# A change to a kernel

A Trainium2 kernel in Tile for eight cores. Each change is traced through the code before it is run; then its result is given, and at the end why.

## The inputs

From the reference program:

~~~python
kernel_name = 'mk_macaron_d1_jaxref_r4_59a067'
~~~

The reference program's inputs, by name, type and shape, before any split over the cores:

~~~text
L0_attn_x: bfloat16 [4, 2048, 256]
L0_attn_Wq: bfloat16 [256, 256]
L0_attn_Wk: bfloat16 [256, 256]
L0_attn_Wv: bfloat16 [256, 256]
L0_attn_Wproj: bfloat16 [256, 256]
L0_attn_lq1: bfloat16 [16]
L0_attn_lk1: bfloat16 [16]
L0_attn_lq2: bfloat16 [16]
L0_attn_lk2: bfloat16 [16]
L0_ffn_w_gate: bfloat16 [704, 256]
L0_ffn_w_up: bfloat16 [704, 256]
L0_ffn_w_down: bfloat16 [256, 704]
~~~

## The kernel

This version passes the check below.

~~~python
import math
import numpy as np
import concourse.bass as bass
import concourse.tile as tile
from concourse import mybir
F32 = mybir.dt.float32
BF = mybir.dt.bfloat16
I32 = mybir.dt.int32
I16 = mybir.dt.int16
ACT = mybir.ActivationFunctionType
OP = mybir.AluOpType
AX = mybir.AxisListType
LAMBDA_INIT = 0.8 - 0.6 * math.exp(-0.3 * 4)
RMS_EPS = float(np.finfo(np.float32).eps)
LN_EPS = 1e-5
GROUPS = [list(range(8))]
def input_shard_spec():
    return {
        "L0_attn_x": (("core_a", "core_b"), None, None),
        "L0_attn_Wq": ("hbm", None),
        "L0_attn_Wk": ("hbm", None),
        "L0_attn_Wv": ("hbm", None),
        "L0_ffn_w_down": (("core_a", "core_b", "hbm"), None),
    }
def kernel(tc, ins, outs):
    nc = tc.nc
    V, S, G, PE = nc.vector, nc.scalar, nc.gpsimd, nc.tensor
    x_in = ins["L0_attn_x"]
    out = outs[0]
    cst = tc.sbuf_pool(name="cst", bufs=1)
    wk = tc.sbuf_pool(name="wk", bufs=2)
    pp = tc.sbuf_pool(name="pp", bufs=6)
    ps_st = tc.psum_pool(name="ps_st", bufs=2)
    ps_pv = tc.psum_pool(name="ps_pv", bufs=2)
    ps_mm = tc.psum_pool(name="ps_mm", bufs=2)
    evp = tc.sbuf_pool(name="evp", bufs=2)
    with cst as cst, evp as evp, wk as wk, pp as pp, ps_st as ps_st, ps_pv as ps_pv, ps_mm as ps_mm:
        sp_pid = nc.sync.partition_id()
        pe_pid = nc.tensor.partition_id()
        sp_half = sp_pid % 2
        pe_half = pe_pid % 2
        pe_b = pe_pid // 2
        ident = cst.tile([128, 128], BF, name="ident")
        G.memset(ident[:], 0.0)
        G.affine_select(out=ident[:], in_=ident[:], compare_op=OP.not_equal, fill=1.0, base=0,
                        pattern=[[-1, 128]], channel_multiplier=1)
        cmask = cst.tile([128, 128], BF, name="cmask")
        G.memset(cmask[:], 1.0)
        G.affine_select(out=cmask[:], in_=cmask[:], compare_op=OP.is_ge, fill=0.0, base=0,
                        pattern=[[1, 128]], channel_multiplier=-1)
        inv = 1.0 / 10000.0 ** (np.arange(0, 16, 2, dtype=np.float32) / 16)
        fr = np.outer(np.arange(2048, dtype=np.float32), inv)
        c8, s8 = np.cos(fr), np.sin(fr)
        tab = np.concatenate([c8, c8, s8, -s8], axis=1).astype(np.float32)
        tab = tab.reshape(16, 128, 32).transpose(1, 0, 2).reshape(128, 16 * 32)
        sm = np.zeros((128, 2), np.float32)
        sm[(np.arange(128) // 16) % 2 == 0, 0] = 1.0
        sm[(np.arange(128) // 16) % 2 == 1, 1] = 1.0
        tab_d = nc.inline_tensor(np.ascontiguousarray(tab), name="rope_tab")
        sm_d = nc.inline_tensor(sm, name="slot_mask")
        rtab = cst.tile([128, 16, 32], BF, name="rtab")
        smask = cst.tile([128, 2], F32, name="smask")
        xo = []
        for c in range(4):
            t = cst.tile([128, 2, 256], BF, name=f"xo{c}")
            xo.append(t)
        wz = cst.tile([128, 704], BF, name="wz")
        V.memset(wz[:], 0.0)
        wg = ins["L0_ffn_w_gate"].rearrange("(b j) c -> b j c", j=16)
        wu = ins["L0_ffn_w_up"].rearrange("(b j) c -> b j c", j=16)
        for jj in range(2):
            nc.sync.dma_start(out=wz[jj * 44:(jj + 1) * 44, 0:256].unsqueeze(1), in_=wg[:, bass.ds(sp_pid * 2 + jj, 1), :])
            nc.sync.dma_start(out=wz[jj * 44:(jj + 1) * 44, 256:512].unsqueeze(1), in_=wu[:, bass.ds(sp_pid * 2 + jj, 1), :])
        nc.sync.dma_start(out=wz[96:128, :], in_=ins["L0_ffn_w_down"][:, :])
        for c in range(4):
            nc.sync.dma_start(
                out=xo[c][:],
                in_=x_in[0, bass.ds(sp_half * 256 + 512 * c, 256), :].rearrange("(t p) f -> p t f", p=128))
        wqkv = cst.tile([128, 3, 256], BF, name="wqkv")
        for i, n in enumerate(("L0_attn_Wq", "L0_attn_Wk")):
            src = ins[n][:, :].rearrange("(s g d) c -> s g d c", s=2, g=4)
            for s in range(2):
                for g in range(4):
                    p0 = 32 * g + 16 * s
                    S.dma_start(out=wqkv[p0:p0 + 16, i, :], in_=src[s, g])
        S.dma_start(out=wqkv[:, 2, :], in_=ins["L0_attn_Wv"][:, :])
        wpr = cst.tile([128, 2, 256], BF, name="wpr")
        S.dma_start(out=wpr[:], in_=ins["L0_attn_Wproj"][:, :].rearrange("(o p) c -> p o c", p=128))
        lqk = cst.tile([128, 4, 16], BF, name="lqk")
        for i, n in enumerate(("L0_attn_lq1", "L0_attn_lk1", "L0_attn_lq2", "L0_attn_lk2")):
            S.dma_start(out=lqk[:, i, :], in_=ins[n][:].unsqueeze(0).to_broadcast([128, 16]))
        G.dma_start(out=rtab[:].rearrange("p a b -> p (a b)"), in_=tab_d[:, :])
        G.dma_start(out=smask[:], in_=sm_d[:, :])
        def rsqrt(x, shape, tag, post=None):
            y = wk.tile(shape, F32, name=f"nr_y{tag}")
            a = wk.tile(shape, F32, name=f"nr_a{tag}")
            yi = y[:].bitcast(I32)
            V.tensor_scalar(yi, x.bitcast(I32), 1, None, op0=OP.logical_shift_right)
            V.tensor_scalar(yi, yi, -1.0, float(0x5F3759DF), op0=OP.mult, op1=OP.add)
            for it in range(2):
                V.tensor_tensor(a[:], y[:], y[:], op=OP.mult)
                V.scalar_tensor_tensor(a[:], a[:], -0.5, x, op0=OP.mult, op1=OP.mult)
                V.scalar_tensor_tensor(y[:], a[:], 1.5, y[:], op0=OP.add, op1=OP.mult)
            if post is not None:
                V.tensor_scalar(y[:], y[:], post, None, op0=OP.mult)
            return y
        def layernorm_stats(srcs, tag):
            T = len(srcs)
            st = wk.tile([128, T, 6], F32, name=f"ln_st{tag}")
            mv = wk.tile([128, T, 2], F32, name=f"ln_mv{tag}")
            ve = wk.tile([128, T], F32, name=f"ln_ve{tag}")
            for t in range(T):
                V.bn_stats(st[:, t, :], srcs[t])
                V.bn_aggr(mv[:, t, :], st[:, t, :])
            V.tensor_scalar(ve[:], mv[:, :, 1], LN_EPS, None, op0=OP.add)
            return mv, rsqrt(ve[:], [128, T], tag)
        def quant(h, T, nb, tag, floor):
            sh = [128, T, 16, nb]
            ab = wk.tile(sh, BF, name=f"q_ab{tag}")
            V.tensor_scalar(ab[:].bitcast(I16), h.bitcast(I16), 0x7FFF, None, op0=OP.bitwise_and)
            for w in (8, 4, 2, 1):
                V.tensor_tensor(ab[:, :, 0:w, :], ab[:, :, 0:w, :], ab[:, :, w:2 * w, :], op=OP.max)
            sc = wk.tile([128, T, nb], F32, name=f"q_sc{tag}")
            rs = wk.tile([128, T, nb], F32, name=f"q_rs{tag}")
            scb = wk.tile([128, T, 1, nb], BF, name=f"q_scb{tag}")
            rsb = wk.tile([128, T, 1, nb], BF, name=f"q_rsb{tag}")
            V.tensor_scalar(sc[:], ab[:, :, 0, :], 1.0 / 6.0, floor, op0=OP.mult, op1=OP.max)
            V.reciprocal(rs[:], sc[:])
            V.tensor_copy(scb[:, :, 0, :], sc[:])
            V.tensor_copy(rsb[:, :, 0, :], rs[:])
            e = wk.tile(sh, BF, name=f"q_e{tag}")
            V.tensor_tensor(h, h, rsb[:].to_broadcast(sh), op=OP.mult)
            V.tensor_scalar(e[:].bitcast(I16), h.bitcast(I16), 0x7F80, None, op0=OP.bitwise_and)
            V.tensor_scalar(e[:], e[:], 1.0, 96.0, op0=OP.max, op1=OP.mult)
            V.tensor_tensor(h, h, e[:], op=OP.add)
            V.tensor_tensor(h, h, e[:], op=OP.subtract)
            V.tensor_tensor(h, h, scb[:].to_broadcast(sh), op=OP.mult)
        wv3 = wz[:].rearrange("p (b j) -> p b j", j=16)
        wam = cst.tile([128, 44], F32, name="wam")
        wsc = cst.tile([128, 44], F32, name="wsc")
        wrs = cst.tile([128, 44], F32, name="wrs")
        wxn = cst.tile([128, 44, 16], F32, name="wxn")
        wm = cst.tile([128, 44, 16], F32, name="wm")
        V.tensor_reduce(wam[:], wv3, axis=AX.X, op=OP.max, apply_absolute_value=True)
        V.tensor_scalar(wsc[:], wam[:], 1.0 / 6.0, 1e-12, op0=OP.mult, op1=OP.max)
        V.reciprocal(wrs[:], wsc[:])
        V.tensor_scalar(wrs[:], wrs[:], 1.0 - 2.0 ** -22, None, op0=OP.mult)
        V.tensor_tensor(wxn[:], wv3, wrs[:].unsqueeze(2).to_broadcast([128, 44, 16]), op=OP.mult)
        V.tensor_scalar(wm[:].bitcast(I32), wxn[:].bitcast(I32), 0x7F800000, None, op0=OP.bitwise_and)
        V.tensor_scalar(wm[:], wm[:], 1.0, 1.5 * 2 ** 22, op0=OP.max, op1=OP.mult)
        V.tensor_tensor(wxn[:], wxn[:], wm[:], op=OP.add)
        V.tensor_tensor(wxn[:], wxn[:], wm[:], op=OP.subtract)
        wgu = cst.tile([128, 2, 16, 16], BF, name="wgu")
        wdn = cst.tile([128, 16, 44], BF, name="wdn")
        for gu in range(2):
            V.tensor_tensor(wgu[:, gu].rearrange("p j b -> p b j"), wxn[:, gu * 16:(gu + 1) * 16, :],
                            wsc[:, gu * 16:(gu + 1) * 16].unsqueeze(2).to_broadcast([128, 16, 16]), op=OP.mult)
        V.tensor_tensor(wdn[96:128].rearrange("p j b -> p b j"), wxn[96:128],
                        wsc[96:128].unsqueeze(2).to_broadcast([32, 44, 16]), op=OP.mult)
        wloc = cst.tile([128, 544], BF, name="wloc")
        wall = cst.tile([128, 8, 544], BF, name="wall")
        G.memset(wloc[:], 0.0)
        pt = ps_mm.tile([128, 2, 2, 88], BF, name="mm")
        for kt in range(2):
            for gu in range(2):
                PE.transpose(pt[:, kt, gu, :], wgu[0:88, gu, 8 * kt:8 * kt + 8, :].rearrange("p j b -> p (j b)"), ident[0:88, 0:88])
        S.copy(wloc[:, 0:352], pt[:].rearrange("p a b c -> p (a b c)"))
        pt = ps_mm.tile([128, 6, 32], BF, name="mm")
        wdf = wdn[96:128].rearrange("p j b -> p (j b)")
        for kt in range(6):
            n = 128 if kt < 5 else 64
            PE.transpose(pt[0:n, kt, :], wdf[:, kt * 128:kt * 128 + n], ident[96:128, 96:128])
        S.copy(wloc[:, 352:512], pt[:, 0:5, :].rearrange("p a b -> p (a b)"))
        S.copy(wloc[0:64, 512:544], pt[0:64, 5, :])
        def bcast(dst, src):
            with tc.collective(replica_groups=GROUPS, shared_outs=[dst[:]], sems=1) as cc:
                inc = cc.remote_dma_broadcast_einops(dst[:], src[:], remote_sem=cc.sems[0], repeat="R p f -> S p R f")
                cc.wait_inc(cc.sems[0], inc, acquire=[dst[:]])
        bcast(wall, wloc)
        wT = cst.tile([128, 2, 384], BF, name="wT")
        wpT = cst.tile([128, 2, 256], BF, name="wpT")
        def attn_weights():
            for ct in range(2):
                pt = ps_mm.tile([128, 3, 128], BF, name="mm")
                for i in range(3):
                    PE.transpose(pt[:, i, :], wqkv[:, i, ct * 128:(ct + 1) * 128], ident[:])
                S.copy(wT[:, ct, 0:256], pt[:, 0:2, :].rearrange("p a b -> p (a b)"))
                vs = wk.tile([128, 4], F32, name="vs")
                vf = wk.tile([128, 4, 32], F32, name="vf")
                V.tensor_copy(vf[:], pt[:, 2, :].rearrange("p (h e) -> p h e", e=32))
                V.tensor_reduce(vs[:], vf[:], axis=AX.X, op=OP.add)
                V.tensor_scalar(vs[:], vs[:], 1.0 / 32.0, None, op0=OP.mult)
                V.tensor_tensor(wT[:, ct, 256:384].rearrange("p (h e) -> p h e", e=32), vf[:],
                                vs[:].unsqueeze(2).to_broadcast([128, 4, 32]), op=OP.subtract)
            for ct in range(2):
                pt = ps_mm.tile([128, 2, 128], BF, name="mm")
                for o in range(2):
                    PE.transpose(pt[:, o, :], wpr[:, o, ct * 128:(ct + 1) * 128], ident[:])
                S.copy(wpT[:, ct, :], pt[:].rearrange("p a b -> p (a b)"))
        lam = cst.tile([128, 1], F32, name="lam")
        def lam_calc():
            lp = cst.tile([128, 2, 16], F32, name="lp")
            ls = cst.tile([128, 2], F32, name="ls")
            lv = lqk[:].rearrange("p (a b) d -> p a b d", b=2)
            V.tensor_tensor(lp[:], lv[:, :, 0, :], lv[:, :, 1, :], op=OP.mult)
            V.tensor_reduce(ls[:], lp[:], axis=AX.X, op=OP.add)
            S.activation(ls[:], ls[:], ACT.Exp)
            V.tensor_tensor(lam[:], ls[:, 0:1], ls[:, 1:2], op=OP.subtract)
            V.tensor_scalar(lam[:], lam[:], LAMBDA_INIT, None, op0=OP.add)
        def ffn(srcs, emit_out, tag):
            mv, rstd = layernorm_stats(srcs, "f")
            xq = wk.tile([128, 2, 16, 16], BF, name="xq")
            for t in range(2):
                V.tensor_scalar(xq[:, t], srcs[t].rearrange("p (b j) -> p j b", j=16),
                                mv[:, t, 0:1], rstd[:, t:t + 1], op0=OP.subtract, op1=OP.mult)
            quant(xq[:], 2, 16, "x", 1e-12)
            xqT = wk.tile([128, 2, 256], BF, name="xqT")
            pt = ps_mm.tile([128, 2, 256], BF, name="mm")
            xf = xq[:].rearrange("p t j b -> p t (j b)")
            for t in range(2):
                for kt in range(2):
                    PE.transpose(pt[:, kt, t * 128:(t + 1) * 128], xf[:, t, kt * 128:(kt + 1) * 128], ident[:])
            V.tensor_copy(xqT[:], pt[:])
            for t in range(2):
                h = wk.tile([128, 16, 44], BF, name="h")
                hf = h[:].rearrange("p j b -> p (j b)")
                for pc in range(2):
                    pg = ps_mm.tile([128, 352], F32, name="mm")
                    pu = ps_mm.tile([128, 352], F32, name="mm")
                    for gu, pt in ((0, pg), (1, pu)):
                        for kt in range(2):
                            o = kt * 176 + gu * 88
                            PE.matmul(pt[:], xqT[:, kt, t * 128:(t + 1) * 128], wall[:, 4 * pc:4 * pc + 4, o:o + 88],
                                      start=(kt == 0), stop=(kt == 1))
                    th = wk.tile([128, 352], BF, name="th")
                    S.activation(th[:], pg[:], ACT.Tanh, scale=0.5)
                    V.scalar_tensor_tensor(th[:], th[:], 1.0, pg[:], op0=OP.add, op1=OP.mult)
                    V.tensor_tensor(hf[:, pc * 352:(pc + 1) * 352], th[:], pu[:], op=OP.mult)
                quant(h[:].unsqueeze(1), 1, 44, "h", 2e-12)
                pt = ps_mm.tile([128, 6, 128], BF, name="mm")
                hT = wk.tile([128, 6, 128], BF, name="hT")
                for kt in range(6):
                    n = 128 if kt < 5 else 64
                    PE.transpose(pt[0:n, kt, :], hf[:, kt * 128:kt * 128 + n], ident[:])
                V.tensor_copy(hT[:, 0:5, :], pt[:, 0:5, :])
                V.tensor_copy(hT[0:64, 5, :], pt[0:64, 5, :])
                py = ps_mm.tile([128, 256], F32, name="mm")
                for kt in range(6):
                    n = 128 if kt < 5 else 64
                    PE.matmul(py[:], hT[0:n, kt, :], wall[0:n, :, 352 + kt * 32:352 + kt * 32 + 32],
                              start=(kt == 0), stop=(kt == 5))
                emit_out(t, py)
        x1 = [cst.tile([128, 2, 256], F32, name=f"x1_{c}") for c in range(4)]
        ev1 = {}
        ev2 = {}
        ev3 = {}
        def ffn1(c):
            def emit(t, py):
                V.scalar_tensor_tensor(x1[c][:, t, :], py[:], 0.25, xo[c][:, t, :], op0=OP.mult, op1=OP.add)
            ffn([xo[c][:, t, :] for t in range(2)], emit, "1")
            mv, rstd = layernorm_stats([x1[c][:, t, :] for t in range(2)], "a")
            xn = wk.tile([128, 2, 256], BF, name="xn")
            mine = wk.tile([128, 512], BF, name="mine1")
            pt = ps_mm.tile([128, 2, 256], BF, name="mm")
            for t in range(2):
                V.tensor_scalar(xn[:, t, :], x1[c][:, t, :], mv[:, t, 0:1], rstd[:, t:t + 1], op0=OP.subtract, op1=OP.mult)
                for ct in range(2):
                    PE.transpose(pt[:, ct, t * 128:(t + 1) * 128], xn[:, t, ct * 128:(ct + 1) * 128], ident[:])
            V.tensor_copy(mine[:], pt[:].rearrange("p a b -> p (a b)"))
            ev1[c] = evp.tile([128, 8, 512], BF, name="ev1")
            bcast(ev1[c], mine)
        qT = [cst.tile([128, 512], BF, name=f"qT{c}") for c in range(4)]
        kT = [[cst.tile([128, 512], BF, name=f"kT{c}_{s}") for s in range(2)] for c in range(4)]
        va = [cst.tile([128, 4, 4, 33], BF, name=f"va{c}") for c in range(4)]
        def qkv(c):
            G.memset(va[c][:, :, :, 32:33], 1.0)
            qk = wk.tile([128, 4, 16, 16], BF, name="qk")
            for rt in range(4):
                pq = ps_mm.tile([128, 384], F32, name="mm")
                for ct in range(2):
                    o = ct * 256 + (rt % 2) * 128
                    PE.matmul(pq[:], ev1[c][:, bass.ds(pe_b * 2 + rt // 2, 1), o:o + 128].rearrange("p a b -> p (a b)"),
                              wT[:, ct, :], start=(ct == 0), stop=(ct == 1))
                V.tensor_copy(qk[:, rt].rearrange("p m d -> p (m d)"), pq[:, 0:256])
                V.tensor_copy(va[c][:, rt, :, 0:32], pq[:, 256:384].rearrange("p (h e) -> p h e", e=32))
            sq = wk.tile([128, 4, 16, 16], BF, name="sq")
            ss = wk.tile([128, 64], F32, name="ss")
            V.tensor_tensor(sq[:], qk[:], qk[:], op=OP.mult)
            V.tensor_reduce(ss[:].rearrange("p (a b) -> p a b", b=16), sq[:], axis=AX.X, op=OP.add)
            V.tensor_scalar(ss[:], ss[:], 1.0 / 16.0, RMS_EPS, op0=OP.mult, op1=OP.add)
            r = rsqrt(ss[:], [128, 64], "qk")
            fl = "p t m d -> p (t m) d"
            qn = wk.tile([128, 4, 16, 16], BF, name="qn")
            t2 = wk.tile([128, 4, 16, 16], BF, name="t2")
            V.tensor_tensor(qn[:].rearrange(fl), qk[:].rearrange(fl), r[:].unsqueeze(2).to_broadcast([128, 64, 16]), op=OP.mult)
            tb = rtab[:, 4 * c:4 * c + 4, :].unsqueeze(2)
            G.tensor_tensor(t2[:, :, :, 0:8], qn[:, :, :, 8:16], tb[:, :, :, 16:24].to_broadcast([128, 4, 16, 8]), op=OP.mult)
            G.tensor_tensor(t2[:, :, :, 8:16], qn[:, :, :, 0:8], tb[:, :, :, 24:32].to_broadcast([128, 4, 16, 8]), op=OP.mult)
            G.tensor_tensor(qk[:], qn[:], tb[:, :, :, 0:16].to_broadcast([128, 4, 16, 16]), op=OP.mult)
            G.tensor_tensor(qk[:], qk[:], t2[:], op=OP.add)
            for i in range(2):
                pt = ps_mm.tile([128, 512], BF, name="mm")
                for rt in range(4):
                    PE.transpose(pt[:, rt * 128:(rt + 1) * 128], qk[:, rt, i * 8:(i + 1) * 8, :].rearrange("p m d -> p (m d)"), ident[:])
                if i == 0:
                    V.tensor_copy(qT[c][:], pt[:])
                else:
                    for s in range(2):
                        V.tensor_scalar(kT[c][s][:], pt[:], smask[:, s:s + 1], None, op0=OP.mult)
        def attn(c):
            oc = wk.tile([128, 4, 4, 32], F32, name="oc")
            dd = wk.tile([128, 4, 4], F32, name="dd")
            for h in range(4):
                s = h // 2
                pv = ps_pv.tile([128, 4, 2, 33], F32, name="pv")
                groups = [[(kb, 0, 512, 0)] for kb in range(4 * c)]
                groups += [[(4 * c, 0, 512, 0)], [(4 * c + 1, 0, 384, 128), (4 * c + 3, 384, 128, 384)], [(4 * c + 2, 0, 256, 256)]]
                n_pv = sum(2 * (w // 128) for g in groups for (_, _, w, _) in g)
                done = 0
                for gr in groups:
                    st = ps_st.tile([128, 2, 512], F32, name="st")
                    W = sum(w for (_, _, w, _) in gr)
                    for (kb, co, w, q0) in gr:
                        for i in range(2):
                            g = 32 * (2 * (h % 2) + i)
                            PE.matmul(st[:, i, co:co + w], kT[kb // 4][s][g:g + 32, (kb % 4) * 128:(kb % 4 + 1) * 128],
                                      qT[c][g:g + 32, q0:q0 + w], start=True, stop=True)
                    p = pp.tile([128, 2, 512], BF, name="p")
                    S.activation(p[:, :, 0:W], st[:, :, 0:W], ACT.Exp, scale=0.25)
                    for (kb, co, w, q0) in gr:
                        if kb >= 4 * c:
                            G.tensor_tensor(p[:, :, co:co + 128], p[:, :, co:co + 128],
                                            cmask[:].unsqueeze(1).to_broadcast([128, 2, 128]), op=OP.mult)
                    for (kb, co, w, q0) in gr:
                        for i in range(2):
                            for tt in range(w // 128):
                                t = q0 // 128 + tt
                                PE.matmul(pv[:, t, i, :], p[:, i, co + tt * 128:co + (tt + 1) * 128], va[kb // 4][:, kb % 4, h, :],
                                          start=(done == 0), stop=(done == n_pv - 1))
                                done += 1
                ov = wk.tile([128, 4, 2, 33], F32, name="ov")
                V.tensor_copy(ov[:], pv[:])
                dl = wk.tile([128, 4, 1], F32, name="dl")
                tb_ = wk.tile([128, 4, 32], F32, name="tb")
                V.tensor_scalar(dl[:], ov[:, :, 0, 32:33], lam[:, 0:1], None, op0=OP.mult)
                V.tensor_tensor(dd[:, :, h:h + 1], ov[:, :, 0, 32:33], ov[:, :, 1, 32:33], op=OP.mult)
                V.tensor_tensor(oc[:, :, h, :], ov[:, :, 0, 0:32], ov[:, :, 1, 32:33].to_broadcast([128, 4, 32]), op=OP.mult)
                V.tensor_tensor(tb_[:], ov[:, :, 1, 0:32], dl[:].to_broadcast([128, 4, 32]), op=OP.mult)
                V.tensor_tensor(oc[:, :, h, :], oc[:, :, h, :], tb_[:], op=OP.subtract)
            osq = wk.tile([128, 16, 32], F32, name="osq")
            ovr = wk.tile([128, 16], F32, name="ovr")
            ocf = oc[:].rearrange("p t h e -> p (t h) e")
            ddf = dd[:].rearrange("p t h -> p (t h)")
            V.tensor_tensor(osq[:], ocf, ocf, op=OP.mult)
            V.tensor_reduce(ovr[:], osq[:], axis=AX.X, op=OP.add)
            V.tensor_tensor(ddf, ddf, ddf, op=OP.mult)
            V.tensor_scalar(ddf, ddf, 32.0 * LN_EPS, None, op0=OP.mult)
            V.tensor_tensor(ovr[:], ovr[:], ddf, op=OP.add)
            r = rsqrt(ovr[:], [128, 16], "o", post=math.sqrt(32.0) * (1.0 - LAMBDA_INIT))
            on = wk.tile([128, 16, 32], BF, name="on")
            V.tensor_tensor(on[:], ocf, r[:].unsqueeze(2).to_broadcast([128, 16, 32]), op=OP.mult)
            mine = wk.tile([128, 512], BF, name="mine2")
            pt = ps_mm.tile([128, 512], BF, name="mm")
            for t in range(4):
                PE.transpose(pt[:, t * 128:(t + 1) * 128], on[:, 4 * t:4 * t + 4, :].rearrange("p h e -> p (h e)"), ident[:])
            V.tensor_copy(mine[:], pt[:])
            ev2[c] = evp.tile([128, 8, 512], BF, name="ev2")
            bcast(ev2[c], mine)
        def ffn2(c):
            x2 = wk.tile([128, 2, 256], F32, name="x2")
            for t in range(2):
                py = ps_mm.tile([128, 256], F32, name="mm")
                for hh in range(2):
                    PE.matmul(py[:], ev2[c][:, bass.ds(pe_b * 2 + hh, 1), bass.ds(pe_half * 256 + t * 128, 128)].rearrange("p a b -> p (a b)"),
                              wpT[:, hh, :], start=(hh == 0), stop=(hh == 1))
                V.tensor_tensor(x2[:, t, :], x1[c][:, t, :], py[:], op=OP.add)
            fo = wk.tile([128, 512], BF, name="fo")
            def emit(t, py):
                V.scalar_tensor_tensor(fo[:, t * 256:(t + 1) * 256], py[:], 0.25, x2[:, t, :], op0=OP.mult, op1=OP.add)
            ffn([x2[:, t, :] for t in range(2)], emit, "2")
            ev3[c] = evp.tile([128, 8, 512], BF, name="ev3")
            bcast(ev3[c], fo)
            ov = out[:, :, :].rearrange("b (c h t p) f -> c b h p t f", c=4, h=2, t=2)
            for b in range(4):
                for h in range(2):
                    nc.sync.dma_start(out=ov[c, b, h], in_=ev3[c][:, 2 * b + h, :].rearrange("p (t f) -> p t f", t=2))
        ffn1(0)
        attn_weights()
        lam_calc()
        qkv(0)
        ffn1(1)
        qkv(1)
        attn(0)
        ffn1(2)
        qkv(2)
        attn(1)
        ffn2(0)
        ffn1(3)
        qkv(3)
        attn(2)
        ffn2(1)
        attn(3)
        ffn2(2)
        ffn2(3)
~~~

## The check

Each version is built for the chip and then run in the instruction-level simulator with its race detector on. The run must end, and the outputs must be finite and agree with the reference within bounds. A version can fail by a data race, a semaphore race, a deadlock, NaN or inf, wrong values, a read of memory that it has not written, or a refusal by the build. The simulator fills memory that was never written with NaN and refuses most reads of bytes that still belong to an earlier tile. Tile gives a tile its slot at its first write; tiles of one tag take their slots in the order in which the code first writes them, while other ready work may be reordered; a deadlock over slots is found when the kernel is built.

## Change 1, to the kernel above

~~~diff
--- before.py
+++ after.py
@@ -7,6 +7,7 @@
 BF = mybir.dt.bfloat16
 I32 = mybir.dt.int32
 I16 = mybir.dt.int16
+F16 = mybir.dt.float16
 ACT = mybir.ActivationFunctionType
 OP = mybir.AluOpType
 AX = mybir.AxisListType
@@ -31,8 +32,8 @@
     wk = tc.sbuf_pool(name="wk", bufs=2)
     pp = tc.sbuf_pool(name="pp", bufs=6)
     ps_st = tc.psum_pool(name="ps_st", bufs=2)
-    ps_pv = tc.psum_pool(name="ps_pv", bufs=2)
-    ps_mm = tc.psum_pool(name="ps_mm", bufs=2)
+    ps_pv = tc.psum_pool(name="ps_pv", bufs=1)
+    ps_mm = tc.psum_pool(name="ps_mm", bufs=3)
     evp = tc.sbuf_pool(name="evp", bufs=2)
     with cst as cst, evp as evp, wk as wk, pp as pp, ps_st as ps_st, ps_pv as ps_pv, ps_mm as ps_mm:
         sp_pid = nc.sync.partition_id()
@@ -44,22 +45,19 @@
         G.memset(ident[:], 0.0)
         G.affine_select(out=ident[:], in_=ident[:], compare_op=OP.not_equal, fill=1.0, base=0,
                         pattern=[[-1, 128]], channel_multiplier=1)
-        cmask = cst.tile([128, 128], BF, name="cmask")
-        G.memset(cmask[:], 1.0)
-        G.affine_select(out=cmask[:], in_=cmask[:], compare_op=OP.is_ge, fill=0.0, base=0,
-                        pattern=[[1, 128]], channel_multiplier=-1)
+        qkr = []
+        for i in range(2):
+            t = cst.tile([128, 4, 2, 8, 32], BF, name=f"qkr{i}")
+            qkr.append(t)
+            G.memset(t[:, :, :, :, 16:32], 0.0)
+            G.memset(t[:, :, 1, :, 16:17], 1.0)
         inv = 1.0 / 10000.0 ** (np.arange(0, 16, 2, dtype=np.float32) / 16)
         fr = np.outer(np.arange(2048, dtype=np.float32), inv)
         c8, s8 = np.cos(fr), np.sin(fr)
         tab = np.concatenate([c8, c8, s8, -s8], axis=1).astype(np.float32)
         tab = tab.reshape(16, 128, 32).transpose(1, 0, 2).reshape(128, 16 * 32)
-        sm = np.zeros((128, 2), np.float32)
-        sm[(np.arange(128) // 16) % 2 == 0, 0] = 1.0
-        sm[(np.arange(128) // 16) % 2 == 1, 1] = 1.0
         tab_d = nc.inline_tensor(np.ascontiguousarray(tab), name="rope_tab")
-        sm_d = nc.inline_tensor(sm, name="slot_mask")
         rtab = cst.tile([128, 16, 32], BF, name="rtab")
-        smask = cst.tile([128, 2], F32, name="smask")
         xo = []
         for c in range(4):
             t = cst.tile([128, 2, 256], BF, name=f"xo{c}")
@@ -78,11 +76,7 @@
                 in_=x_in[0, bass.ds(sp_half * 256 + 512 * c, 256), :].rearrange("(t p) f -> p t f", p=128))
         wqkv = cst.tile([128, 3, 256], BF, name="wqkv")
         for i, n in enumerate(("L0_attn_Wq", "L0_attn_Wk")):
-            src = ins[n][:, :].rearrange("(s g d) c -> s g d c", s=2, g=4)
-            for s in range(2):
-                for g in range(4):
-                    p0 = 32 * g + 16 * s
-                    S.dma_start(out=wqkv[p0:p0 + 16, i, :], in_=src[s, g])
+            S.dma_start(out=wqkv[:, i, :], in_=ins[n][:, :])
         S.dma_start(out=wqkv[:, 2, :], in_=ins["L0_attn_Wv"][:, :])
         wpr = cst.tile([128, 2, 256], BF, name="wpr")
         S.dma_start(out=wpr[:], in_=ins["L0_attn_Wproj"][:, :].rearrange("(o p) c -> p o c", p=128))
@@ -90,7 +84,6 @@
         for i, n in enumerate(("L0_attn_lq1", "L0_attn_lk1", "L0_attn_lq2", "L0_attn_lk2")):
             S.dma_start(out=lqk[:, i, :], in_=ins[n][:].unsqueeze(0).to_broadcast([128, 16]))
         G.dma_start(out=rtab[:].rearrange("p a b -> p (a b)"), in_=tab_d[:, :])
-        G.dma_start(out=smask[:], in_=sm_d[:, :])
         def rsqrt(x, shape, tag, post=None):
             y = wk.tile(shape, F32, name=f"nr_y{tag}")
             a = wk.tile(shape, F32, name=f"nr_a{tag}")
@@ -116,40 +109,31 @@
             return mv, rsqrt(ve[:], [128, T], tag)
         def quant(h, T, nb, tag, floor):
             sh = [128, T, 16, nb]
-            ab = wk.tile(sh, BF, name=f"q_ab{tag}")
-            V.tensor_scalar(ab[:].bitcast(I16), h.bitcast(I16), 0x7FFF, None, op0=OP.bitwise_and)
-            for w in (8, 4, 2, 1):
-                V.tensor_tensor(ab[:, :, 0:w, :], ab[:, :, 0:w, :], ab[:, :, w:2 * w, :], op=OP.max)
-            sc = wk.tile([128, T, nb], F32, name=f"q_sc{tag}")
-            rs = wk.tile([128, T, nb], F32, name=f"q_rs{tag}")
-            scb = wk.tile([128, T, 1, nb], BF, name=f"q_scb{tag}")
-            rsb = wk.tile([128, T, 1, nb], BF, name=f"q_rsb{tag}")
-            V.tensor_scalar(sc[:], ab[:, :, 0, :], 1.0 / 6.0, floor, op0=OP.mult, op1=OP.max)
-            V.reciprocal(rs[:], sc[:])
-            V.tensor_copy(scb[:, :, 0, :], sc[:])
-            V.tensor_copy(rsb[:, :, 0, :], rs[:])
-            e = wk.tile(sh, BF, name=f"q_e{tag}")
-            V.tensor_tensor(h, h, rsb[:].to_broadcast(sh), op=OP.mult)
-            V.tensor_scalar(e[:].bitcast(I16), h.bitcast(I16), 0x7F80, None, op0=OP.bitwise_and)
-            V.tensor_scalar(e[:], e[:], 1.0, 96.0, op0=OP.max, op1=OP.mult)
-            V.tensor_tensor(h, h, e[:], op=OP.add)
-            V.tensor_tensor(h, h, e[:], op=OP.subtract)
-            V.tensor_tensor(h, h, scb[:].to_broadcast(sh), op=OP.mult)
+            am = wk.tile([128, T, nb], F32, name=f"q_am{tag}")
+            sc = wk.tile([128, T, 1, nb], BF, name=f"q_sc{tag}")
+            rs = wk.tile([128, T, 1, nb], BF, name=f"q_rs{tag}")
+            xn = wk.tile(sh, F16, name=f"q_xn{tag}")
+            V.tensor_reduce(am[:], h.rearrange("p t j b -> p t b j"), axis=AX.X, op=OP.max, apply_absolute_value=True)
+            V.tensor_scalar(sc[:, :, 0, :], am[:], 2.0 ** 14 / 6.0, floor * 2.0 ** 14, op0=OP.mult, op1=OP.max)
+            with nc.allow_low_precision(reason="block scale in bf16"):
+                V.reciprocal(rs[:], sc[:])
+            V.tensor_tensor(xn[:], h, rs[:].to_broadcast(sh), op=OP.mult)
+            xi = xn[:].bitcast(I16)
+            V.tensor_scalar(xi, xi, 255, None, op0=OP.add)
+            V.tensor_scalar(xi, xi, -512, None, op0=OP.bitwise_and)
+            V.tensor_tensor(h, xn[:], sc[:].to_broadcast(sh), op=OP.mult)
         wv3 = wz[:].rearrange("p (b j) -> p b j", j=16)
         wam = cst.tile([128, 44], F32, name="wam")
         wsc = cst.tile([128, 44], F32, name="wsc")
         wrs = cst.tile([128, 44], F32, name="wrs")
-        wxn = cst.tile([128, 44, 16], F32, name="wxn")
-        wm = cst.tile([128, 44, 16], F32, name="wm")
+        wxn = cst.tile([128, 44, 16], F16, name="wxn")
         V.tensor_reduce(wam[:], wv3, axis=AX.X, op=OP.max, apply_absolute_value=True)
-        V.tensor_scalar(wsc[:], wam[:], 1.0 / 6.0, 1e-12, op0=OP.mult, op1=OP.max)
+        V.tensor_scalar(wsc[:], wam[:], 2.0 ** 14 / 6.0, 1e-12 * 2.0 ** 14, op0=OP.mult, op1=OP.max)
         V.reciprocal(wrs[:], wsc[:])
-        V.tensor_scalar(wrs[:], wrs[:], 1.0 - 2.0 ** -22, None, op0=OP.mult)
         V.tensor_tensor(wxn[:], wv3, wrs[:].unsqueeze(2).to_broadcast([128, 44, 16]), op=OP.mult)
-        V.tensor_scalar(wm[:].bitcast(I32), wxn[:].bitcast(I32), 0x7F800000, None, op0=OP.bitwise_and)
-        V.tensor_scalar(wm[:], wm[:], 1.0, 1.5 * 2 ** 22, op0=OP.max, op1=OP.mult)
-        V.tensor_tensor(wxn[:], wxn[:], wm[:], op=OP.add)
-        V.tensor_tensor(wxn[:], wxn[:], wm[:], op=OP.subtract)
+        wxi = wxn[:].bitcast(I16)
+        V.tensor_scalar(wxi, wxi, 255, None, op0=OP.add)
+        V.tensor_scalar(wxi, wxi, -512, None, op0=OP.bitwise_and)
         wgu = cst.tile([128, 2, 16, 16], BF, name="wgu")
         wdn = cst.tile([128, 16, 44], BF, name="wdn")
         for gu in range(2):
@@ -207,11 +191,16 @@
             S.activation(ls[:], ls[:], ACT.Exp)
             V.tensor_tensor(lam[:], ls[:, 0:1], ls[:, 1:2], op=OP.subtract)
             V.tensor_scalar(lam[:], lam[:], LAMBDA_INIT, None, op0=OP.add)
-        def ffn(srcs, emit_out, tag):
+        def evac(onact, dst, src):
+            if onact:
+                S.copy(dst, src)
+            else:
+                V.tensor_copy(dst, src)
+        def ffn(srcs, emit_out, onact, wide, silu):
             mv, rstd = layernorm_stats(srcs, "f")
             xq = wk.tile([128, 2, 16, 16], BF, name="xq")
             for t in range(2):
-                V.tensor_scalar(xq[:, t], srcs[t].rearrange("p (b j) -> p j b", j=16),
+                (V if wide else G).tensor_scalar(xq[:, t], srcs[t].rearrange("p (b j) -> p j b", j=16),
                                 mv[:, t, 0:1], rstd[:, t:t + 1], op0=OP.subtract, op1=OP.mult)
             quant(xq[:], 2, 16, "x", 1e-12)
             xqT = wk.tile([128, 2, 256], BF, name="xqT")
@@ -220,60 +209,68 @@
             for t in range(2):
                 for kt in range(2):
                     PE.transpose(pt[:, kt, t * 128:(t + 1) * 128], xf[:, t, kt * 128:(kt + 1) * 128], ident[:])
-            V.tensor_copy(xqT[:], pt[:])
+            evac(onact, xqT[:], pt[:])
             for t in range(2):
                 h = wk.tile([128, 16, 44], BF, name="h")
                 hf = h[:].rearrange("p j b -> p (j b)")
                 for pc in range(2):
-                    pg = ps_mm.tile([128, 352], F32, name="mm")
-                    pu = ps_mm.tile([128, 352], F32, name="mm")
+                    if wide:
+                        pgu = ps_st.tile([128, 2, 512], F32, name="st")
+                        pg, pu = pgu[:, 0, 0:352], pgu[:, 1, 0:352]
+                    else:
+                        pg = ps_mm.tile([128, 352], F32, name="mm")[:]
+                        pu = ps_mm.tile([128, 352], F32, name="mm")[:]
                     for gu, pt in ((0, pg), (1, pu)):
                         for kt in range(2):
                             o = kt * 176 + gu * 88
-                            PE.matmul(pt[:], xqT[:, kt, t * 128:(t + 1) * 128], wall[:, 4 * pc:4 * pc + 4, o:o + 88],
+                            PE.matmul(pt, xqT[:, kt, t * 128:(t + 1) * 128], wall[:, 4 * pc:4 * pc + 4, o:o + 88],
                                       start=(kt == 0), stop=(kt == 1))
                     th = wk.tile([128, 352], BF, name="th")
-                    S.activation(th[:], pg[:], ACT.Tanh, scale=0.5)
-                    V.scalar_tensor_tensor(th[:], th[:], 1.0, pg[:], op0=OP.add, op1=OP.mult)
-                    V.tensor_tensor(hf[:, pc * 352:(pc + 1) * 352], th[:], pu[:], op=OP.mult)
-                quant(h[:].unsqueeze(1), 1, 44, "h", 2e-12)
+                    if silu:
+                        S.activation(th[:], pg, ACT.Silu)
+                    else:
+                        S.activation(th[:], pg, ACT.Tanh, scale=0.5)
+                        V.scalar_tensor_tensor(th[:], th[:], 1.0, pg, op0=OP.add, op1=OP.mult)
+                    V.tensor_tensor(hf[:, pc * 352:(pc + 1) * 352], th[:], pu, op=OP.mult)
+                quant(h[:].unsqueeze(1), 1, 44, "h", 1e-12 if silu else 2e-12)
                 pt = ps_mm.tile([128, 6, 128], BF, name="mm")
                 hT = wk.tile([128, 6, 128], BF, name="hT")
                 for kt in range(6):
                     n = 128 if kt < 5 else 64
                     PE.transpose(pt[0:n, kt, :], hf[:, kt * 128:kt * 128 + n], ident[:])
-                V.tensor_copy(hT[:, 0:5, :], pt[:, 0:5, :])
-                V.tensor_copy(hT[0:64, 5, :], pt[0:64, 5, :])
+                evac(onact, hT[:, 0:5, :], pt[:, 0:5, :])
+                evac(onact, hT[0:64, 5, :], pt[0:64, 5, :])
                 py = ps_mm.tile([128, 256], F32, name="mm")
                 for kt in range(6):
                     n = 128 if kt < 5 else 64
                     PE.matmul(py[:], hT[0:n, kt, :], wall[0:n, :, 352 + kt * 32:352 + kt * 32 + 32],
                               start=(kt == 0), stop=(kt == 5))
-                emit_out(t, py)
+                emit_out(t, py, 0.5 if silu else 0.25)
         x1 = [cst.tile([128, 2, 256], F32, name=f"x1_{c}") for c in range(4)]
         ev1 = {}
         ev2 = {}
         ev3 = {}
         def ffn1(c):
-            def emit(t, py):
-                V.scalar_tensor_tensor(x1[c][:, t, :], py[:], 0.25, xo[c][:, t, :], op0=OP.mult, op1=OP.add)
-            ffn([xo[c][:, t, :] for t in range(2)], emit, "1")
+            def emit(t, py, f):
+                V.scalar_tensor_tensor(x1[c][:, t, :], py[:], f, xo[c][:, t, :], op0=OP.mult, op1=OP.add)
+            ffn([xo[c][:, t, :] for t in range(2)], emit, c < 3, c == 0, c == 0)
             mv, rstd = layernorm_stats([x1[c][:, t, :] for t in range(2)], "a")
             xn = wk.tile([128, 2, 256], BF, name="xn")
             mine = wk.tile([128, 512], BF, name="mine1")
             pt = ps_mm.tile([128, 2, 256], BF, name="mm")
             for t in range(2):
-                V.tensor_scalar(xn[:, t, :], x1[c][:, t, :], mv[:, t, 0:1], rstd[:, t:t + 1], op0=OP.subtract, op1=OP.mult)
+                (V if c == 0 else G).tensor_scalar(xn[:, t, :], x1[c][:, t, :], mv[:, t, 0:1], rstd[:, t:t + 1], op0=OP.subtract, op1=OP.mult)
                 for ct in range(2):
                     PE.transpose(pt[:, ct, t * 128:(t + 1) * 128], xn[:, t, ct * 128:(ct + 1) * 128], ident[:])
-            V.tensor_copy(mine[:], pt[:].rearrange("p a b -> p (a b)"))
+            evac(c < 3, mine[:], pt[:].rearrange("p a b -> p (a b)"))
             ev1[c] = evp.tile([128, 8, 512], BF, name="ev1")
             bcast(ev1[c], mine)
-        qT = [cst.tile([128, 512], BF, name=f"qT{c}") for c in range(4)]
-        kT = [[cst.tile([128, 512], BF, name=f"kT{c}_{s}") for s in range(2)] for c in range(4)]
+        qT = [cst.tile([128, 2, 512], BF, name=f"qT{c}") for c in range(4)]
+        kT = [cst.tile([128, 2, 512], BF, name=f"kT{c}") for c in range(4)]
         va = [cst.tile([128, 4, 4, 33], BF, name=f"va{c}") for c in range(4)]
+        for c in range(4):
+            G.memset(va[c][:, :, :, 32:33], 1.0)
         def qkv(c):
-            G.memset(va[c][:, :, :, 32:33], 1.0)
             qk = wk.tile([128, 4, 16, 16], BF, name="qk")
             for rt in range(4):
                 pq = ps_mm.tile([128, 384], F32, name="mm")
@@ -282,7 +279,7 @@
                     PE.matmul(pq[:], ev1[c][:, bass.ds(pe_b * 2 + rt // 2, 1), o:o + 128].rearrange("p a b -> p (a b)"),
                               wT[:, ct, :], start=(ct == 0), stop=(ct == 1))
                 V.tensor_copy(qk[:, rt].rearrange("p m d -> p (m d)"), pq[:, 0:256])
-                V.tensor_copy(va[c][:, rt, :, 0:32], pq[:, 256:384].rearrange("p (h e) -> p h e", e=32))
+                evac(c < 2, va[c][:, rt, :, 0:32], pq[:, 256:384].rearrange("p (h e) -> p h e", e=32))
             sq = wk.tile([128, 4, 16, 16], BF, name="sq")
             ss = wk.tile([128, 64], F32, name="ss")
             V.tensor_tensor(sq[:], qk[:], qk[:], op=OP.mult)
@@ -294,27 +291,27 @@
             t2 = wk.tile([128, 4, 16, 16], BF, name="t2")
             V.tensor_tensor(qn[:].rearrange(fl), qk[:].rearrange(fl), r[:].unsqueeze(2).to_broadcast([128, 64, 16]), op=OP.mult)
             tb = rtab[:, 4 * c:4 * c + 4, :].unsqueeze(2)
-            G.tensor_tensor(t2[:, :, :, 0:8], qn[:, :, :, 8:16], tb[:, :, :, 16:24].to_broadcast([128, 4, 16, 8]), op=OP.mult)
-            G.tensor_tensor(t2[:, :, :, 8:16], qn[:, :, :, 0:8], tb[:, :, :, 24:32].to_broadcast([128, 4, 16, 8]), op=OP.mult)
-            G.tensor_tensor(qk[:], qn[:], tb[:, :, :, 0:16].to_broadcast([128, 4, 16, 16]), op=OP.mult)
-            G.tensor_tensor(qk[:], qk[:], t2[:], op=OP.add)
+            E = V if c == 0 else G
+            E.tensor_tensor(t2[:, :, :, 0:8], qn[:, :, :, 8:16], tb[:, :, :, 16:24].to_broadcast([128, 4, 16, 8]), op=OP.mult)
+            E.tensor_tensor(t2[:, :, :, 8:16], qn[:, :, :, 0:8], tb[:, :, :, 24:32].to_broadcast([128, 4, 16, 8]), op=OP.mult)
+            E.tensor_tensor(qk[:], qn[:], tb[:, :, :, 0:16].to_broadcast([128, 4, 16, 16]), op=OP.mult)
+            qr = qkr[c % 2]
+            E.tensor_tensor(qr[:].rearrange("p t i m d -> p t (i m) d")[:, :, :, 0:16], qk[:], t2[:], op=OP.add)
             for i in range(2):
-                pt = ps_mm.tile([128, 512], BF, name="mm")
-                for rt in range(4):
-                    PE.transpose(pt[:, rt * 128:(rt + 1) * 128], qk[:, rt, i * 8:(i + 1) * 8, :].rearrange("p m d -> p (m d)"), ident[:])
-                if i == 0:
-                    V.tensor_copy(qT[c][:], pt[:])
-                else:
-                    for s in range(2):
-                        V.tensor_scalar(kT[c][s][:], pt[:], smask[:, s:s + 1], None, op0=OP.mult)
+                pt = ps_mm.tile([128, 2, 512], BF, name="mm")
+                for mg in range(2):
+                    for rt in range(4):
+                        PE.transpose(pt[:, mg, rt * 128:(rt + 1) * 128],
+                                     qr[:, rt, i, 4 * mg:4 * mg + 4, :].rearrange("p m d -> p (m d)"), ident[:])
+                evac(c < 2 or i == 0 and c < 3, (qT[c] if i == 0 else kT[c])[:], pt[:])
         def attn(c):
             oc = wk.tile([128, 4, 4, 32], F32, name="oc")
             dd = wk.tile([128, 4, 4], F32, name="dd")
             for h in range(4):
-                s = h // 2
+                mg = h // 2
                 pv = ps_pv.tile([128, 4, 2, 33], F32, name="pv")
-                groups = [[(kb, 0, 512, 0)] for kb in range(4 * c)]
-                groups += [[(4 * c, 0, 512, 0)], [(4 * c + 1, 0, 384, 128), (4 * c + 3, 384, 128, 384)], [(4 * c + 2, 0, 256, 256)]]
+                groups = [[(4 * c, 0, 512, 0)], [(4 * c + 1, 0, 384, 128), (4 * c + 3, 384, 128, 384)], [(4 * c + 2, 0, 256, 256)]]
+                groups += [[(kb, 0, 512, 0)] for kb in range(4 * c)]
                 n_pv = sum(2 * (w // 128) for g in groups for (_, _, w, _) in g)
                 done = 0
                 for gr in groups:
@@ -323,14 +320,14 @@
                     for (kb, co, w, q0) in gr:
                         for i in range(2):
                             g = 32 * (2 * (h % 2) + i)
-                            PE.matmul(st[:, i, co:co + w], kT[kb // 4][s][g:g + 32, (kb % 4) * 128:(kb % 4 + 1) * 128],
-                                      qT[c][g:g + 32, q0:q0 + w], start=True, stop=True)
+                            PE.matmul(st[:, i, co:co + w], kT[kb // 4][g:g + 32, mg, (kb % 4) * 128:(kb % 4 + 1) * 128],
+                                      qT[c][g:g + 32, mg, q0:q0 + w], start=True, stop=True)
                     p = pp.tile([128, 2, 512], BF, name="p")
                     S.activation(p[:, :, 0:W], st[:, :, 0:W], ACT.Exp, scale=0.25)
                     for (kb, co, w, q0) in gr:
                         if kb >= 4 * c:
-                            G.tensor_tensor(p[:, :, co:co + 128], p[:, :, co:co + 128],
-                                            cmask[:].unsqueeze(1).to_broadcast([128, 2, 128]), op=OP.mult)
+                            G.affine_select(out=p[:, :, co:co + 128], in_=p[:, :, co:co + 128], compare_op=OP.is_ge, fill=0.0,
+                                            base=0, pattern=[[0, 2], [1, 128]], channel_multiplier=-1)
                     for (kb, co, w, q0) in gr:
                         for i in range(2):
                             for tt in range(w // 128):
@@ -342,11 +339,12 @@
                 V.tensor_copy(ov[:], pv[:])
                 dl = wk.tile([128, 4, 1], F32, name="dl")
                 tb_ = wk.tile([128, 4, 32], F32, name="tb")
-                V.tensor_scalar(dl[:], ov[:, :, 0, 32:33], lam[:, 0:1], None, op0=OP.mult)
-                V.tensor_tensor(dd[:, :, h:h + 1], ov[:, :, 0, 32:33], ov[:, :, 1, 32:33], op=OP.mult)
-                V.tensor_tensor(oc[:, :, h, :], ov[:, :, 0, 0:32], ov[:, :, 1, 32:33].to_broadcast([128, 4, 32]), op=OP.mult)
-                V.tensor_tensor(tb_[:], ov[:, :, 1, 0:32], dl[:].to_broadcast([128, 4, 32]), op=OP.mult)
-                V.tensor_tensor(oc[:, :, h, :], oc[:, :, h, :], tb_[:], op=OP.subtract)
+                E = G if c < 3 else V
+                E.tensor_scalar(dl[:], ov[:, :, 0, 32:33], lam[:, 0:1], None, op0=OP.mult)
+                E.tensor_tensor(dd[:, :, h:h + 1], ov[:, :, 0, 32:33], ov[:, :, 1, 32:33], op=OP.mult)
+                E.tensor_tensor(oc[:, :, h, :], ov[:, :, 0, 0:32], ov[:, :, 1, 32:33].to_broadcast([128, 4, 32]), op=OP.mult)
+                E.tensor_tensor(tb_[:], ov[:, :, 1, 0:32], dl[:].to_broadcast([128, 4, 32]), op=OP.mult)
+                E.tensor_tensor(oc[:, :, h, :], oc[:, :, h, :], tb_[:], op=OP.subtract)
             osq = wk.tile([128, 16, 32], F32, name="osq")
             ovr = wk.tile([128, 16], F32, name="ovr")
             ocf = oc[:].rearrange("p t h e -> p (t h) e")
@@ -375,9 +373,9 @@
                               wpT[:, hh, :], start=(hh == 0), stop=(hh == 1))
                 V.tensor_tensor(x2[:, t, :], x1[c][:, t, :], py[:], op=OP.add)
             fo = wk.tile([128, 512], BF, name="fo")
-            def emit(t, py):
-                V.scalar_tensor_tensor(fo[:, t * 256:(t + 1) * 256], py[:], 0.25, x2[:, t, :], op0=OP.mult, op1=OP.add)
-            ffn([x2[:, t, :] for t in range(2)], emit, "2")
+            def emit(t, py, f):
+                V.scalar_tensor_tensor(fo[:, t * 256:(t + 1) * 256], py[:], f, x2[:, t, :], op0=OP.mult, op1=OP.add)
+            ffn([x2[:, t, :] for t in range(2)], emit, c == 3, c == 3, c == 3)
             ev3[c] = evp.tile([128, 8, 512], BF, name="ev3")
             bcast(ev3[c], fo)
             ov = out[:, :, :].rearrange("b (c h t p) f -> c b h p t f", c=4, h=2, t=2)
@@ -388,17 +386,17 @@
         attn_weights()
         lam_calc()
         qkv(0)
+        attn(0)
         ffn1(1)
         qkv(1)
-        attn(0)
+        attn(1)
         ffn1(2)
         qkv(2)
-        attn(1)
-        ffn2(0)
+        attn(2)
         ffn1(3)
         qkv(3)
-        attn(2)
+        ffn2(0)
+        attn(3)
         ffn2(1)
-        attn(3)
         ffn2(2)
         ffn2(3)
~~~

### Trace

1. The hunks, in order.
 - F16 is added. `ps_pv` goes from 2 to 1 bufs and `ps_mm` from 2 to 3.
 - `cmask` and `smask` go. Two `qkr` tiles with memset pads arrive.
 - Wq and Wk load straight, one DMA each.
 - `quant` and the weight quantisation round in fp16 bits, with scales carrying 2^14.
 - `evac` picks the engine. `ffn` gains `onact`, `wide` and `silu`, and its wide form uses tag `st`.
 - `qT` and `kT` become [128, 2, 512], and the `va` ones column is set early.
 - RoPE writes `qkr`, and the transposes take 32-row slots.
 - `attn` puts diagonal groups first, masks by `affine_select`, and moves small arithmetic to G.
 - The calls at the end are reordered, with `evp` still at 2 bufs.

2. PSUM banks. `st` is 2 x 512 x 4 = 4096 bytes, two banks, times 2 bufs = 4. `pv` is 4 x 2 x 33 x 4 = 1056 bytes, one bank, times 1. `mm` has as its largest tile [128, 2, 512] BF = 2048 bytes, one bank, times 3. The sum is 8, exactly what exists. The narrow `ffn` holds `pg` and `pu` together, two of three `mm` slots, and frees both before the transpose tile needs anything. With one `pv`, head h+1 waits for `V.tensor_copy(ov[:], pv[:])` of head h, which needs nothing from head h+1.

3. SBUF grows by 8 KiB for `qkr` and 4 KiB for `qT`. `kT` stays at 8 KiB, and `wm`, half of `wxn`, `q_ab` and `q_e` shrink it again. Growth is small.

4. Does the fp16 rounding give the fp4 grid? `sc` is max * 2^14 / 6, so `xn` is v * 2^-14 with |v| up to about 6. At v = 1 the fp16 value is 2^-14, the smallest normal; v = 0.5 is a subnormal with bits 512. For 1, 1.5, 2, 3, 4 and 6 one mantissa bit suffices, bit 9 = 512. Adding 255 and masking with -512 rounds to that spacing, exact halves going toward zero. For v = 0.75 the bits are 768: 768 + 255 = 1023, masked to 512, so 0.5. Tie-even gave 1; this occurs only on exact ties.

5. Negatives: -0.0 is int16 -32768; plus 255 is -32513; the mask returns 0x8000. The magnitude grows within the sign, so negatives work. The add is exact in fp32 below 2^24. The bitwise instruction is separate from the arithmetic one, so no mix arises. A max slightly above 6 from bf16 `rs` stays below 7 and returns 6. Zero blocks use floor 1e-12 * 2^14, nonzero, so the reciprocal is finite. `wz` rows 88 to 95 hold zeros from the memset and give 0. The bf16 reciprocal sits under `allow_low_precision`.

6. Is head indexing kept? Before, source row s*64 + g*16 + d went to 32g + 16s + d, and head h read s = h//2, g = 2(h%2)+i: subhead 4s+g = 2h+i. Now m is the source subhead, `mg` = h//2, and the local slot is 2(h%2)+i: again 2h+i. For h = 3, i = 1: mg 1, slot 3, m = 7. For h = 0, i = 0: m = 0.

7. Who writes rows 16 to 31 of each slot? `G.memset(t[:, :, :, :, 16:32], 0.0)` covers both i, then k gets 1.0 at d = 16. Q keeps 0 there, so the product adds 1 * 0. The transpose copies all 128 rows, so no NaN enters the K=32 matmul. `qkr[c % 2]` is rewritten at c = 2 over d 0:16 only; the pads survive. It must follow the c = 0 transposes, an access pair on one tile that Tile tracks.

8. The st matmuls: i = 0 and i = 1 are different row tiles and write `st[:, 0]` and `st[:, 1]`, different banks. Within the two-block group each bank keeps one row tile. The Trainium skill's PSUM page makes different row tiles in one bank a collision; that is avoided.

9. PV accumulation with reordered groups. Only `done == 0` carries start, clearing the bank's bits. At c = 1 the first group is (4, 0, 512, 0): it covers t 0 to 3 and both i, 8 matmuls, each finding a clear bit or starting. Later groups add. n_pv at c = 1 is 8 + 8 + 4 + 4*8 = 52, unchanged, and stop falls on the last.

10. The mask: the select value is q minus partition, kept at >= 0. `cmask` had the same pattern; `[0, 2]` repeats over i. Its bytes were written by Exp over 0:W, and for the second block co = 384 with W = 512.

11. New G work reads `ov`, `lam`, `dl`, `oc`, `tb_`, `srcs`, `x1`, `mv` and `rstd`, all SBUF; none is PSUM. `evac` puts PSUM reads on S or V only. In `qkv`, V and S both read the `pq` bank; Tile serialises two engines on one bank.

12. The wide path: `pgu[:, 0, 0:352]` and `pgu[:, 1, 0:352]` sit in separate banks, and each accumulation has its own start. Silu gives x*sigmoid(x), while the tanh form gives twice that; factors 0.5 and 0.25 and floors 1e-12 and 2e-12 match. Silu is a listed function.

13. Slots in the new call order. ev2[0] and ev2[1] fill tag `ev2`. attn(2) needs a third while ev2[0] is read only in ffn2(0), called after ffn1(3) and qkv(3). Is this a cycle? The broadcast of ev2[2] waits for the `py` matmuls of ffn2(0). Those need `mm` slots behind ffn1(3) and qkv(3), which need ev1[3]. ev1[3] takes tag `ev1`, whose older slot, ev1[1], is free after qkv(1). None of that reads ev2[2]; attn(2) already allotted its `mm` and `wk` tiles before the broadcast. `mine2` has two bufs. So the data and tag edges hold no cycle, if the ev1[3] broadcast may go ahead of the blocked ev2[2] one. The printed lines use separate collectives and show no edge between them; whether the builder keeps collectives in order is not shown.

14. The same at attn(3): ev2[3] waits for ev2[1], read in ffn2(1). Those matmuls need only `mm` slots past attn(3), whose tiles end before its broadcast. ffn2(0)'s ev3 is another tag. No edge back appears.

15. Weighing: the arithmetic, layout, bank and pad checks close. The riskiest new access is the first write of ev2[2] with two `ev2` slots. It is closed by the `ev1` tag being separate, so ffn1(3), qkv(3) and ffn2(0) can proceed. A forced order of collectives would turn it into a build deadlock. The forecast is a pass, with that doubt remaining.

Verdict before the run: it passes the check (chance of passing: 66 in 100).

### Result

The version deadlocked.

~~~text
concourse.bass_interp.DeadlockException: Deadlock detected!
Tile ev2_2286 (needed by I-2287, InstRemoteDMABroadcastHostgenTriggerAnt from kernel.py::160) is waiting for a slot of tag 'ev2' (without tag= or offset=, a tile's tag is its name) of pool 'evp' (bufs=2); all of that tag's slots are held by ev2_1397, ev2_716.
If the tiles on a line above must be live at the same time, raise bufs= for their tag or give some of them another tag.
Core 0, ins I-2289, InstRemoteDMABroadcastHostgenTriggerAnt from kernel.py::161 deadlocked waiting for instruction I-2287, InstRemoteDMABroadcastHostgenTriggerAnt from kernel.py::160 to complete in instruction I-2289
Core 0, ins I-2290, InstRemoteWaitInc from kernel.py::162 deadlocked waiting for instruction I-2289, InstRemoteDMABroadcastHostgenTriggerAnt from kernel.py::161 to complete in instruction I-2290
Core 0, ins I-2290, InstRemoteWaitInc from kernel.py::162 deadlocked waiting for instruction I-2287, InstRemoteDMABroadcastHostgenTriggerAnt from kernel.py::160 to start in instruction I-2290
Core 0, ins I-2459, InstRemoteDMABroadcastHostgenTriggerAnt from kernel.py::160 deadlocked waiting for instruction I-2290, InstRemoteWaitInc from kernel.py::162 to start in instruction I-2459
Core 0, ins I-2460, InstRegisterAlu from kernel.py::160 deadlocked waiting for instruction I-2289, InstRemoteDMABroadcastHostgenTriggerAnt from kernel.py::161 to start in instruction I-2460
Core 0, ins I-2461, InstRemoteDMABroadcastHostgenTriggerAnt from kernel.py::161 deadlocked waiting for instruction I-2459, InstRemoteDMABroadcastHostgenTriggerAnt from kernel.py::160 to complete in instruction I-2461
Core 0, ins I-2462, InstRemoteWaitInc from kernel.py::162 deadlocked waiting for instruction I-2461, InstRemoteDMABroadcastHostgenTriggerAnt from kernel.py::161 to complete in instruction I-2462
Core 0, ins I-2462, InstRemoteWaitInc from kernel.py::162 dead
~~~

## Trying a fix

The message has I-2287 waiting to write ev2_2286, by call order `ev2[2]`, while ev2_1397 and ev2_716 hold both `ev2` slots. I-2290 waits for I-2287, and the next broadcast, I-2459 (likely `ev1[3]`), waits for I-2290 to start. That is the collective order left open in step 13. Moving `ffn2(0)` behind `ffn1(3)` and `qkv(3)` sets it off: `ffn2(0)`, the last reader of `ev2[0]`, sits behind `mm` tiles that need `ev1[3]`. The message is cut inside I-2462's line. A repair must supply a third `ev2` slot. A separate pool keeps the new call order and leaves `ev1` and `ev3` at two. `ev2[3]` then reuses `ev2[0]`, which `ffn2(0)` reads before `attn(3)`, so step 14's wait goes too.

~~~diff
--- before.py
+++ after.py
@@ -36,5 +36,6 @@
     ps_mm = tc.psum_pool(name="ps_mm", bufs=3)
     evp = tc.sbuf_pool(name="evp", bufs=2)
-    with cst as cst, evp as evp, wk as wk, pp as pp, ps_st as ps_st, ps_pv as ps_pv, ps_mm as ps_mm:
+    ev2p = tc.sbuf_pool(name="ev2p", bufs=3)
+    with cst as cst, evp as evp, ev2p as ev2p, wk as wk, pp as pp, ps_st as ps_st, ps_pv as ps_pv, ps_mm as ps_mm:
         sp_pid = nc.sync.partition_id()
         pe_pid = nc.tensor.partition_id()
@@ -363,5 +364,5 @@
                 PE.transpose(pt[:, t * 128:(t + 1) * 128], on[:, 4 * t:4 * t + 4, :].rearrange("p h e -> p (h e)"), ident[:])
             V.tensor_copy(mine[:], pt[:])
-            ev2[c] = evp.tile([128, 8, 512], BF, name="ev2")
+            ev2[c] = ev2p.tile([128, 8, 512], BF, name="ev2")
             bcast(ev2[c], mine)
         def ffn2(c):
~~~

With three slots `ev2[2]` is written without any release, so `ev1[3]` can follow it in collective order. `ev2[3]` waits only for `ffn2(0)`, already called. The extra tile costs 8 KiB per partition; a count of the pools gives about 191 KiB against 208 usable. The risk left is a fault that the deadlock hid, such as wrong values from the fp16 rounding or a race in the later calls; that weighs less than the closed cycle. Chance of passing: 85 in 100.

The patched version passed the check.

The run confirms that a third `ev2` slot removes the deadlock and that nothing hidden behind it fails the check; the patched version was not run on a chip. The patch cures the fault for the check and gives up 8 KiB per partition. Naming I-2459 as `ev1[3]` rested on call order. Calling `ffn2(0)` before `ffn1(3)` again is another place to mend, untested, and gives back part of the new order. So the sentence above that a repair must supply a third `ev2` slot is too strict.

## Why change 1 failed

Here a broadcast that waits for a slot holds back the broadcasts after it, as the message's wait lines show. The reader that frees the slot must therefore need none of those, neither through data nor through the first-write order of a shared tag, which the check's text gives. In the kernel before the change `ffn2(0)` stood before `ffn1(3)` and `ffn2(1)` before `attn(3)`, which protected the two slots.

On a chip. The build stops while the instructions are being ordered, so no program exists and nothing reaches a chip.

The trace in hindsight. Step 13 stopped short. It listed almost every leg, even that the matmuls of `ffn2(0)` sit behind `ffn1(3)` and `qkv(3)` through `mm`, and left one open: "if the ev1[3] broadcast may go ahead of the blocked ev2[2] one". The printed code states no such edge, but the new call list showed three `attn` calls before the first `ffn2` against `bufs=2`, where the old list never had more than two `ev2` tiles unread.

Step 15 went wrong. It called the risk "closed by the `ev1` tag being separate". Separate tags do not separate the order of the broadcasts, so nothing was closed.

Step 14's conclusion stands on the printed lines: `ffn2(1)` reads `ev2[1]` and needs no later broadcast. That order with two slots was not run past the first cycle, and in the patched version the wait is gone. The recount of steps 2, 3 and 9 (8 banks, 8 KiB plus 4 KiB, 52 matmuls) agrees.

To carry over. When calls are reordered so that a broadcast's destination tag needs one more live tile than its `bufs`, follow the release of each tile that holds one of the tag's slots, and count as edges both the order of the broadcasts, where they are chained as here, and the first-write order of shared tags such as `mm`.
